# A change to a kernel

A Trainium2 kernel in Tile. Each change is traced through the code before it is run; then its result is given, and at the end why.

## The inputs

From the reference program:

~~~python
kernel_name = 'mk_seq_postln_d2_jaxref_r8_8b5587'
~~~

The reference program's inputs, by name, type and shape:

~~~text
L0_attn_x: float32 [16, 256, 128]
L0_attn_Wq: float32 [128, 128]
L0_attn_Wk: float32 [128, 128]
L0_attn_Wv: float32 [128, 128]
L0_attn_Eq: float32 [129, 8]
L0_attn_Ek: float32 [129, 8]
L0_attn_Ev: float32 [129, 8]
L0_ffn_Wqkv: float32 [6, 128, 3072]
L0_ffn_q_scale: float32 [6, 64]
L0_ffn_k_scale: float32 [6, 64]
L0_ffn_Wo: float32 [6, 1024, 128]
L0_ffn_ln_g: float32 [6, 128]
L0_ffn_ln_b: float32 [6, 128]
L0_ffn_W1: float32 [6, 128, 682]
L0_ffn_b1: float32 [6, 682]
L0_ffn_W2: float32 [6, 341, 128]
L0_ffn_b2: float32 [6, 128]
L1_attn_Wqkv: float32 [128, 384]
L1_attn_bqkv: float32 [384]
L1_attn_Wout: float32 [128, 128]
L1_attn_bout: float32 [128]
L1_ffn_gate_w: float32 [128, 8]
L1_ffn_w1: float32 [8, 128, 64]
L1_ffn_b1: float32 [8, 64]
L1_ffn_w2: float32 [8, 64, 128]
L1_ffn_b2: float32 [8, 128]
~~~

## The kernel

This version passes the check below. Parts that the changes do not touch are left out, as marked.

~~~python
import math
from contextlib import ExitStack
from types import SimpleNamespace
import numpy as np
import concourse.bass as bass
import concourse.tile as tile
from concourse import mybir
from concourse.masks import make_identity
from concourse._compat import with_exitstack
F32 = mybir.dt.float32
AF = mybir.ActivationFunctionType
ALU = mybir.AluOpType
AX = mybir.AxisListType
PSUM = bass.MemoryType.PSUM
DRAM = bass.MemoryType.DRAM
P = 128
NB, S, D = 16, 256, 128
NT = S // P
H, HD = 16, 8
# ... lines 20 to 26 stand in the diff
DI = 341
WIN = 32
QK_SCALE = 8.0
NE, EC = 8, 64
LN_EPS = 1e-5
NEG = -1e30
ENGINES = (
    mybir.EngineType.PE,
    mybir.EngineType.Activation,
    mybir.EngineType.DVE,
    mybir.EngineType.Pool,
)
def shape_constants():
    f = np.float32
    c = {}
    r = np.arange(NREL)[:, None]
# ... lines 43 to 60 stand in the diff
    t = np.arange(S, dtype=f)
    fr = t[:, None] * inv_freq[None, :]
    fr = np.concatenate([fr, fr], -1)
    base = ((half + f(0.4 * DH)) / f(1.4 * DH)).astype(f)
    power = (t - f(S // 2)) / f(WIN // 2)
    scale = np.power(base[None, :], power[:, None]).astype(f)
    scale = np.concatenate([scale, scale], -1)
    inv = (f(1.0) / scale).astype(f)
    sign = np.where(np.arange(DH) < DH // 2, f(-1), f(1))[None, :]
    cos, sin = np.cos(fr).astype(f), np.sin(fr).astype(f) * sign
    rot = np.stack([cos * scale, sin * scale, cos * inv, sin * inv])
    c["rot"] = np.ascontiguousarray(
        rot.reshape(4, NT, P, DH).transpose(2, 0, 1, 3).reshape(P, 4 * NT * DH)
    ).astype(f)
    i = np.arange(P)[:, None]
    j = np.arange(2 * WIN)[None, :]
    seen = (j >= i % WIN) & (j <= i % WIN + WIN)
    c["band1"] = np.where(seen, f(0), f(NEG))
    c["band0"] = np.where(seen & ((i >= WIN) | (j >= WIN)), f(0), f(NEG))
    c["hmask"] = np.tile(np.repeat(np.eye(4, dtype=f), HD, axis=0), (4, 1))
    causal = np.where(np.arange(S)[None, :] <= np.arange(S)[:, None], f(0), f(10000.0))
    c["causal"] = np.ascontiguousarray(
        causal.reshape(NT, P, S).transpose(1, 0, 2).reshape(P, NT * S)
    )
    es = np.zeros((NE, NE // 2, 2, EC), f)
    for e in range(NE):
        es[e, e // 2, e % 2, :] = 1
    c["esel"] = es.reshape(NE, (NE // 2) * 2 * EC)
    low = (np.arange(NE)[None, :] < np.arange(NE)[:, None]).astype(f)
    c["lower"] = np.ascontiguousarray(np.tile(low.reshape(1, -1), (P, 1)))
    return {k: np.ascontiguousarray(v, dtype=f) for k, v in c.items()}
def bcast(ap, shape):
    return ap.to_broadcast(list(shape))
@with_exitstack
def transformer_kernel(ctx: ExitStack, tc: tile.TileContext, I, out: bass.AP):
    nc = tc.nc
    V, A, G, T = nc.vector, nc.scalar, nc.gpsimd, nc.tensor
# ... lines 98 to 105 stand in the diff
        return p2.tile([P, 1024], F32, name="big")
    def small():
        return p1.tile([P, 512], F32, name="small")
    flip = [0]
    def evac(o, i):
        flip[0] += 1
        if flip[0] % 3:
            A.copy(o, i)
        else:
            V.tensor_copy(o, i)
    ident = const.tile([P, P], F32, name="ident")
    make_identity(nc, ident)
    mhalf = const.tile([P, 1], F32, name="mhalf")
    V.memset(mhalf, -0.5)
    xb = [xp.tile([P, NT, D], F32, name=f"xb{b}") for b in range(NB)]
    def inv_sqrt(o, i):
        G.tensor_tensor(o, i, bcast(mhalf, i.shape), ALU.pow)
    def layernorm(o, i):
        st = lnp.tile([P, 6], F32, name="ln_st")
        V.bn_stats(st, i)
        mv = lnp.tile([P, 2], F32, name="ln_mv")
        V.bn_aggr(mv, st)
        ve = lnp.tile([P, 1], F32, name="ln_ve")
        V.tensor_scalar_add(ve, mv[:, 1:2], LN_EPS)
        rs = lnp.tile([P, 1], F32, name="ln_rs")
        inv_sqrt(rs, ve)
        V.tensor_scalar(o, i, mv[:, 0:1], rs, ALU.subtract, ALU.mult)
    def load_weights(i, what):
        if what in "qkv":
            at = "qkv".index(what) * INNER
            t = wq.tile([P, INNER], F32, name=f"w_{what}")
# ... lines 137 to 150 left out
    def load_layer(i):
        return {what: load_weights(i, what) for what in ("q", "k", "v", "o", "w1", "w2")}
    def in_order(first):
        last = {}
        for ins in list(nc.cur_bb.bb.instructions)[first:]:
            if ins.engine not in ENGINES:
                continue
            if ins.engine in last:
                tc.add_manual_dep(
                    ins,
                    last[ins.engine].name,
                    mybir.DependencyInfo(
                        mybir.DependencyClass.NoSync, mybir.DependencyReason.DATA
                    ),
                    reason="order",
                )
            last[ins.engine] = ins
    env = SimpleNamespace(
        big=big,
        small=small,
        evac=evac,
        ident=ident,
        inv_sqrt=inv_sqrt,
        layernorm=layernorm,
        load_layer=load_layer,
# ... lines 176 to 182 stand in the diff
        causal_attention(tc, I, xa, xb, env)
        experts(tc, I, xa, out, env)
# ... lines 185 to 228 stand in the diff
                hi = su.tile([1, HD], F32, name=f"r_{n}hi")
                nc.sync.dma_start(lo, I[f"L0_attn_{n}"][0:P])
                nc.sync.dma_start(hi, I[f"L0_attn_{n}"][P:NREL])
                em[n] = (lo, hi)
            for n in ("c_asc", "c_desc"):
                lo = su.tile([P, NEXT], F32, name=f"r_{n}lo")
                hi = su.tile([1, NEXT], F32, name=f"r_{n}hi")
# ... lines 236 to 281 stand in the diff
            last = NEXT - first - NREL
# ... lines 283 to 505 stand in the diff
    big, small, evac, ident = env.big, env.small, env.evac, env.ident
    HF = DH // 2
    NP = H // 2
    with ExitStack() as octx:
        cst = octx.enter_context(tc.tile_pool(name="w_cst", bufs=1))
        rot = cst.tile([P, 4, NT, DH], F32, name="w_rot")
        nc.sync.dma_start(rot, I["rot"].rearrange("p (a t d) -> p a t d", a=4, t=NT))
# ... lines 513 to 517 left out
        for n in ("q", "k"):
            sc[n] = cst.tile([P, DEPTH, DH], F32, name=f"w_{n}s")
            nc.sync.dma_start(
                sc[n].rearrange("p i d -> p (i d)"),
                I[f"L0_ffn_{n}_scale"].rearrange("i d -> (i d)").partition_broadcast(P),
            )
        b2 = cst.tile([P, DEPTH, D], F32, name="w_b2")
        nc.sync.dma_start(
            b2.rearrange("p i d -> p (i d)"),
            I["L0_ffn_b2"].rearrange("i d -> (i d)").partition_broadcast(P),
# ... lines 528 to 531 left out
        with nc.allow_non_contiguous_dma(reason="small vectors, one element per partition"):
# ... lines 533 to 541 left out
        one = octx.enter_context(tc.tile_pool(name="a_one", bufs=1))
        two = octx.enter_context(tc.tile_pool(name="a_two", bufs=2))
        thr = octx.enter_context(tc.tile_pool(name="a_thr", bufs=3))
        fou = octx.enter_context(tc.tile_pool(name="a_fou", bufs=4))
        NTL = NB * NT
        N = DEPTH * NTL
        weights = [layer0] + [dict() for _ in range(DEPTH - 1)]
        tabs = [None] * DEPTH
        st = [dict() for _ in range(N)]
        xin, xs_of, kT_of, ffn = {}, {}, {}, {}
# ... lines 552 to 581 left out
        def tables(i):
            tabs[i] = {}
            for n, at in (("q", 0), ("k", 2)):
                s_ = sc[n][:, i, :]
# ... lines 586 to 599 left out
        def inputs(m):
            i, b, t = where(m)
            if t == 0:
# ... lines 603 to 605 left out
                xs = thr.tile([P, NT, P + DH], F32, name="a_xs")
# ... lines 607 to 617 left out
        def project(m, j):
# ... lines 619 to 646 left out
        def lengths(m):
            ss = two.tile([P, 2, H], F32, name="a_ss")
# ... lines 649 to 651 left out
        def normalise(m):
            ss = st[m]["ss"]
# ... lines 654 to 659 left out
        def project_v(m):
            i, b, t = where(m)
            xs = xs_of[i, b]
            va = thr.tile([P, 2, NP, DH], F32, name="a_va")
            vb = thr.tile([P, 2, NP, DH], F32, name="a_vb")
            wv = weights[i]["v"].rearrange("p (c e d) -> p c e d", c=NP, e=2)
# ... lines 666 to 688 left out
        def turn(m, j):
            i, b, t = where(m)
            if j == 0:
                dst = two.tile([P, NP, P], F32, name="a_qT")
# ... lines 693 to 733 left out
        def exponentials(m, h0, h1):
            s_ = st[m]
            for h in range(h0, h1):
                A.activation(
                    s_["pr"][:, h],
                    s_["pr"][:, h],
                    AF.Exp,
                    bias=s_["nb"][:, h : h + 1],
                    accum_out=s_["den"][:, h : h + 1],
                )
        def turn_weights(m):
            pT = two.tile([P, NP, P], F32, name="a_pT")
            pr = st[m]["pr"].rearrange("p (c s) k -> p c (s k)", c=NP)
            for c in range(2):
                ps = small().rearrange("p (c s) -> p c s", c=4)
                for k in range(4):
                    T.transpose(ps[:, k, :], pr[:, 4 * c + k, :], ident)
                A.copy(pT[:, 4 * c : 4 * c + 4], ps)
            st[m]["pT"] = pT
# ... lines 753 to 813 left out
        W = 2 * S
# ... lines 815 to 830 left out
            for k, x in enumerate(f["tiles"]):
# ... lines 832 to 912 left out
        first = len(nc.cur_bb.bb.instructions)
# ... lines 914 to 917 left out
        for at in range(N + 9):
# ... lines 919 to 922 left out
def causal_attention(tc, I, xa, xb, env):
    nc = tc.nc
    V, A, G, T = nc.vector, nc.scalar, nc.gpsimd, nc.tensor
    big, small, evac, ident = env.big, env.small, env.evac, env.ident
    layernorm = env.layernorm
    scale = 1.0 / math.sqrt(HD)
    NU = 8
    with ExitStack() as ctx:
        cst = ctx.enter_context(tc.tile_pool(name="c_cst", bufs=1))
        two = ctx.enter_context(tc.tile_pool(name="c_two", bufs=2))
# ... lines 933 to 939 left out
        hmask = cst.tile([P, 4], F32, name="c_hmask")
# ... lines 941 to 945 left out
        bias = cst.tile([P, 2], F32, name="c_bias")
# ... lines 947 to 949 left out
        spread = [cst.tile([P, NT, H, 32], F32, name=f"c_spread{k}") for k in range(3)]
        for v in spread:
            G.memset(v, 0.0)
        st = {}
# ... lines 954 to 957 left out
        def norm(b):
            for t in range(NT):
                layernorm(xb[b][:, t, :], st[b]["y"][:, t, :])
        def turn(b):
            ps = small()
            for t in range(NT):
                T.transpose(ps[:, t * P : (t + 1) * P], xb[b][:, t, :], ident)
            xT = two.tile([P, S], F32, name="c_xT")
            A.copy(xT, ps[:, 0:S])
            st[b]["xT"] = xT
# ... lines 968 to 1006 left out
        def heads(u):
            lc, ap, x = u // 4, u // 2 % 2, u % 2
            return lc, [8 * ap + 4 * k + 2 * x + j for k in range(2) for j in range(2)]
# ... lines 1010 to 1040 left out
        def exponentials(b, u):
            lc, hs = heads(u)
            lg, nb = st[b, u, "lg"]
            for j, h in enumerate(hs):
                A.activation(
                    lg[:, j],
                    lg[:, j],
                    AF.Exp,
                    bias=nb[:, j : j + 1],
                    scale=-1.0,
                    accum_out=st[b, lc]["den"][:, h : h + 1],
                )
        def turn_weights(b, u):
            lc, hs = heads(u)
            lg, _ = st.pop((b, u, "lg"))
            pT = st[b, lc]["pT"]
            for mc in range(NT):
                ps = small().rearrange("p (k j s) -> p k j s", k=2, j=2)
                for j in range(4):
                    T.transpose(ps[:, j // 2, j % 2], lg[:, j, mc * P : (mc + 1) * P], ident)
                h0, x0 = hs[0] // 8 * 8, hs[0] % 4
                o = pT[:, mc, h0 : h0 + 8, :].rearrange("p (k j) s -> p k j s", k=2)
                o = o[:, :, x0 : x0 + 2]
                if mc == 0:
                    A.copy(o, ps)
                else:
                    V.tensor_copy(o, ps)
# ... lines 1068 to 1092 left out
            V.tensor_mul(oT, s_["po"][:, 0:P], rT)
# ... lines 1094 to 1104 left out
        AHEAD = {0: join, 1: norm, 3: turn, 4: project, 5: project_v}
        first = len(nc.cur_bb.bb.instructions)
        for step in AHEAD.values():
            step(0)
        N = NB * NU
        for at in range(N + 9):
# ... lines 1111 to 1126 left out
    V, A, G, T = nc.vector, nc.scalar, nc.gpsimd, nc.tensor
    big, small, evac, ident = env.big, env.small, env.evac, env.ident
    layernorm = env.layernorm
# ... lines 1130 to 1135 left out
        two = ctx.enter_context(tc.tile_pool(name="e_two", bufs=2))
        thr = ctx.enter_context(tc.tile_pool(name="e_thr", bufs=3))
# ... lines 1138 to 1251 left out
    arrays, args = {}, {}
    for name, a in given.items():
        arrays[f"in_{name}_dram"] = a
        args[name] = nc.dram_tensor(
            f"in_{name}_dram", a.shape, mybir.dt.from_np(a.dtype), kind="ExternalInput"
        ).ap()
    shape, dtype = _OUT
# ... lines 1259 to 1265 left out
~~~

## The check

Each version is built for the chip and then run in the instruction-level simulator with its race detector on. The run must end, and the outputs must be finite and agree with the reference within bounds. A version can fail by a data race, a semaphore race, a deadlock, NaN or inf, wrong values, a read of memory that it has not written, or a refusal by the build. The simulator fills memory that was never written with NaN and refuses most reads of bytes that still belong to an earlier tile. Tile gives a tile its slot at its first write; tiles of one tag take their slots in the order in which the code first writes them, while other ready work may be reordered; a deadlock over slots is found when the kernel is built.

## Change 1, to the kernel above

~~~diff
--- before.py
+++ after.py
@@ -20,7 +20,7 @@
 MAXD = 64
 NREL = 2 * MAXD + 1
 NEXT = 2 * S - 1
-NTAB = 2 * S - 16
+NTAB = 2 * P - 4
 DEPTH = 6
 DH = 64
 INNER = H * DH
@@ -43,18 +43,16 @@
     u = np.clip(np.arange(NEXT) - (S - 1), -MAXD, MAXD)[None, :] + MAXD
     c["c_asc"] = (r == u).astype(f)
     c["c_desc"] = np.ascontiguousarray(c["c_asc"][:, ::-1])
-    sel = np.zeros((HD, 16, 16, HD), f)
+    sel = np.zeros((HD, 4, 4, 4, HD), f)
     for d in range(HD):
-        for g in range(16):
-            sel[d, g, g, d] = 1
-    c["sel"] = sel.reshape(HD, 16 * P)
-    ss = np.zeros((16, HD, 8, P), f)
-    for j in range(16):
-        for g in range(8):
-            ss[j, :, g, 16 * g + j] = 1
-    c["sumsel"] = ss.reshape(P, 8 * P)
-    c["seld"] = np.tile(np.eye(HD, dtype=f), (16, 1))
-    c["dmask"] = np.repeat(np.eye(16, dtype=f), HD, axis=0)
+        for g in range(4):
+            sel[d, g, :, g, d] = 1
+    c["sel"] = sel.reshape(HD, 4 * P)
+    pick = np.zeros((4, 4, HD, 4, 4, HD), f)
+    for d in range(HD):
+        for g in range(4):
+            pick[:, :, d, g, g, d] = 1
+    c["pick"] = pick.reshape(P, P)
     c["anti"] = np.ascontiguousarray(np.eye(P, dtype=f)[::-1])
     half = np.arange(0, DH, 2, dtype=f)
     inv_freq = (f(1.0) / np.power(f(10000.0), half / f(DH))).astype(f)
@@ -98,8 +96,6 @@
     const = ctx.enter_context(tc.tile_pool(name="const", bufs=1))
     xp = ctx.enter_context(tc.tile_pool(name="xp", bufs=1))
     lnp = ctx.enter_context(tc.tile_pool(name="lnp", bufs=4))
-    wp = ctx.enter_context(tc.tile_pool(name="wp", bufs=2))
-    wq = ctx.enter_context(tc.tile_pool(name="wq", bufs=1))
     p2 = ctx.enter_context(tc.tile_pool(name="p2", bufs=2, space=PSUM))
     p1 = ctx.enter_context(tc.tile_pool(name="p1", bufs=4, space=PSUM))
     def big():
@@ -176,7 +172,10 @@
         load_weights=load_weights,
         in_order=in_order,
     )
-    layer0 = relative_attention(tc, I, xb, env)
+    relative_attention(tc, I, xb, env)
+    wp = ctx.enter_context(tc.tile_pool(name="wp", bufs=2))
+    wq = ctx.enter_context(tc.tile_pool(name="wq", bufs=1))
+    layer0 = load_layer(0)
     with tc.tile_pool(name="xap", bufs=1) as xap:
         xa = [xap.tile([P, NT, D], F32, name=f"xa{b}") for b in range(NB)]
         local_layers(tc, I, xa, xb, layer0, env)
@@ -185,44 +184,49 @@
 def relative_attention(tc, I, xb, env):
     nc = tc.nc
     V, A, G, T = nc.vector, nc.scalar, nc.gpsimd, nc.tensor
-    big, small, evac, ident = env.big, env.small, env.evac, env.ident
+    big, small, ident = env.big, env.small, env.ident
     layernorm = env.layernorm
     scale = 1.0 / HD**0.5
+    NU = 8
+    C0 = P - 4
+    E0 = MAXD - 4
     with ExitStack() as ctx:
         tab = ctx.enter_context(tc.tile_pool(name="r_tab", bufs=1))
-        xin = ctx.enter_context(tc.tile_pool(name="r_xin", bufs=2))
+        xin = ctx.enter_context(tc.tile_pool(name="r_xin", bufs=3))
         def load_x(b):
             t = xin.tile([P, NT, D], F32, name="r_x")
             nc.sync.dma_start(t, I["L0_attn_x"][b].rearrange("(t p) f -> p t f", p=P))
             return t
-        x_next = load_x(0)
-        wv = tab.tile([P, D], F32, name="r_wv")
-        nc.sync.dma_start(wv, I["L0_attn_Wv"])
-        dmask = tab.tile([P, 16], F32, name="r_dmask")
-        nc.sync.dma_start(dmask, I["dmask"])
-        seld = tab.tile([P, HD], F32, name="r_seld")
-        nc.sync.dma_start(seld, I["seld"])
-        wrep, wpad = {}, {}
+        xs = {0: load_x(0), 1: load_x(1)}
+        w = {}
+        for n in "qkv":
+            w[n] = tab.tile([P, D], F32, name=f"r_w{n}")
+            nc.sync.dma_start(w[n], I[f"L0_attn_W{n}"])
+        mask4 = tab.tile([P, 4], F32, name="r_mask4")
+        nc.sync.dma_start(mask4, I["hmask"])
+        pick = tab.tile([P, 4, 32], F32, name="r_pick")
+        nc.sync.dma_start(pick, I["pick"].rearrange("p (g m) -> p g m", g=4))
+        wrep = {}
+        for n in "qk":
+            wrep[n] = tab.tile([P, H, 4, HD], F32, name=f"r_wrep{n}")
+            G.tensor_copy(
+                wrep[n],
+                bcast(w[n].rearrange("p (h d) -> p h d", h=H).unsqueeze(2), (P, H, 4, HD)),
+            )
         tq = tab.tile([P, NTAB], F32, name="r_tq")
         tk = tab.tile([P, NTAB], F32, name="r_tk")
-        pp = tab.tile([P, NT, S], F32, name="r_pp")
-        tv = tab.tile([P, 384, HD], F32, name="r_tv")
+        tqc = [tab.tile([P, P - 4], F32, name=f"r_tqc{k}") for k in range(2)]
+        tkc = [tab.tile([P, P - 4], F32, name=f"r_tkc{k}") for k in range(2)]
+        eqb = tab.tile([P, 2], F32, name="r_eqb")
+        ekb = tab.tile([P, 2], F32, name="r_ekb")
+        pp = tab.tile([P, P], F32, name="r_pp")
+        ppc = tab.tile([P, MAXD], F32, name="r_ppc")
+        tv = tab.tile([P, P, HD], F32, name="r_tv")
+        tvc = tab.tile([P, MAXD, HD], F32, name="r_tvc")
+        evs = tab.tile([P, NT, HD], F32, name="r_evs")
         with tc.tile_pool(name="r_setup", bufs=1) as su, tc.tile_pool(
             name="r_dram", bufs=1, space=DRAM
         ) as dr:
-            for n, src in (("q", "L0_attn_Wq"), ("k", "L0_attn_Wk")):
-                w = su.tile([P, D], F32, name=f"r_w{n}")
-                nc.sync.dma_start(w, I[src])
-                wrep[n] = tab.tile([P, H, 16, HD], F32, name=f"r_wrep{n}")
-                V.tensor_copy(
-                    wrep[n],
-                    bcast(w.rearrange("p (h d) -> p h d", h=H).unsqueeze(2), (P, H, 16, HD)),
-                )
-                wpad[n] = tab.tile([P, 4, 4, 32], F32, name=f"r_wpad{n}")
-                G.memset(wpad[n], 0.0)
-                G.tensor_copy(
-                    wpad[n][:, :, :, 0:HD], w.rearrange("p (a g d) -> p g a d", a=4, g=4)
-                )
             em, cc = {}, {}
             for n in ("Eq", "Ek"):
                 lo = su.tile([P, HD], F32, name=f"r_{n}lo")
@@ -236,46 +240,52 @@
                 nc.sync.dma_start(lo, I[n][0:P])
                 nc.sync.dma_start(hi, I[n][P:NREL])
                 cc[n] = (lo, hi)
-            sel = su.tile([HD, 16, P], F32, name="r_sel")
-            nc.sync.dma_start(sel, I["sel"].rearrange("d (g m) -> d g m", g=16))
-            sumsel = su.tile([P, 8, P], F32, name="r_sumsel")
-            nc.sync.dma_start(sumsel, I["sumsel"].rearrange("p (g m) -> p g m", g=8))
-            tkq = su.tile([P, NTAB], F32, name="r_tkq")
-            def toeplitz(dst, n, c):
+            sel = su.tile([HD, 4, P], F32, name="r_sel")
+            nc.sync.dma_start(sel, I["sel"].rearrange("d (g m) -> d g m", g=4))
+            ones = su.tile([HD, 1], F32, name="r_ones")
+            V.memset(ones, 1.0)
+            anti = su.tile([P, P], F32, name="r_anti")
+            nc.sync.dma_start(anti, I["anti"])
+            def extended(n, c):
                 ps = small()
                 T.matmul(ps[0:HD, 0:NEXT], lhsT=em[n][0], rhs=cc[c][0], start=True, stop=False)
                 T.matmul(ps[0:HD, 0:NEXT], lhsT=em[n][1], rhs=cc[c][1], start=False, stop=True)
                 ext = su.tile([HD, NEXT], F32, name=f"r_ext{n}{c}")
                 V.tensor_copy(ext, ps[0:HD, 0:NEXT])
+                return ext
+            def toeplitz(dst, ext):
                 ps = small()
-                for j in range(16):
+                for j in range(4):
+                    o = S - 1 - C0 - j
                     T.matmul(
                         ps[:, 0:NTAB],
                         lhsT=sel[:, j, :],
-                        rhs=ext[:, 15 - j : 15 - j + NTAB],
+                        rhs=ext[:, o : o + NTAB],
                         start=(j == 0),
-                        stop=(j == 15),
+                        stop=(j == 3),
                     )
-                V.tensor_copy(dst, ps[:, 0:NTAB])
-            toeplitz(tq, "Eq", "c_asc")
-            toeplitz(tkq, "Ek", "c_asc")
-            toeplitz(tk, "Ek", "c_desc")
-            prod = su.tile([P, NTAB], F32, name="r_prod")
-            V.tensor_mul(prod, tq, tkq)
-            for mc in range(NT):
-                ps = small()
-                for g in range(8):
-                    o = 240 - P * mc - 16 * g
-                    T.matmul(
-                        ps[:, 0:S],
-                        lhsT=sumsel[:, g, :],
-                        rhs=prod[:, o : o + S],
-                        start=(g == 0),
-                        stop=(g == 7),
-                    )
-                V.tensor_copy(pp[:, mc, :], ps[:, 0:S])
-            anti = su.tile([P, P], F32, name="r_anti")
-            nc.sync.dma_start(anti, I["anti"])
+                V.tensor_scalar_mul(dst, ps[:, 0:NTAB], -scale)
+                return ps
+            extq, extk = extended("Eq", "c_asc"), extended("Ek", "c_asc")
+            ps = toeplitz(tq, extq)
+            V.tensor_copy(eqb[:, 0:1], ps[:, 0:1])
+            V.tensor_copy(eqb[:, 1:2], ps[:, NTAB - 1 : NTAB])
+            toeplitz(tk, extended("Ek", "c_desc"))
+            V.tensor_copy(ekb[:, 0:1], tk[:, 0:1])
+            V.tensor_copy(ekb[:, 1:2], tk[:, NTAB - 1 : NTAB])
+            for k in range(2):
+                q0, k0 = (0, P) if k == 0 else (P, 0)
+                qe, ke = (0, NTAB - 1) if k == 0 else (NTAB - 1, 0)
+                V.tensor_scalar_sub(tqc[k], tq[:, q0 : q0 + P - 4], tq[:, qe : qe + 1])
+                V.tensor_scalar_sub(tkc[k], tk[:, k0 : k0 + P - 4], tk[:, ke : ke + 1])
+            prod = su.tile([HD, NEXT], F32, name="r_prod")
+            V.tensor_mul(prod, extq, extk)
+            ps = small()
+            T.matmul(ps[0:1, 0:NEXT], lhsT=ones, rhs=prod, start=True, stop=True)
+            frow = su.tile([1, NEXT], F32, name="r_frow")
+            V.tensor_scalar_mul(frow, ps[0:1, 0:NEXT], -scale)
+            fx = dr.tile([1, NEXT], F32, name="r_fx")
+            nc.sync.dma_start(fx, frow)
             ev = I["L0_attn_Ev"]
             evx = dr.tile([NEXT, HD], F32, name="r_evx")
             first = S - 1 - MAXD
@@ -283,223 +293,432 @@
             nc.sync.dma_start(evx[0:first], bcast(ev[0:1], (first, HD)))
             nc.sync.dma_start(evx[first : first + NREL], ev)
             nc.sync.dma_start(evx[first + NREL : NEXT], bcast(ev[NREL - 1 : NREL], (last, HD)))
-            win = su.tile([P, 384 * HD], F32, name="r_win")
-            nc.sync.dma_start(
-                win, bass.AP(evx.tensor, evx.offset, [[HD, P], [1, 384 * HD]])
-            )
-            tvf = tv.rearrange("p s d -> p (s d)")
-            for i in range(384 * HD // 512):
-                ps = small()
-                T.matmul(
-                    ps, lhsT=anti, rhs=win[:, i * 512 : (i + 1) * 512], start=True, stop=True
-                )
-                V.tensor_copy(tvf[:, i * 512 : (i + 1) * 512], ps)
+            def windows(n, src, d, width, parts):
+                t = su.tile([P, width], F32, name=f"r_win{n}")
+                for p0, p1, o in parts:
+                    nc.sync.dma_start(
+                        t[p0:p1],
+                        bass.AP(
+                            src.tensor, src.offset + d * (o + p0), [[d, p1 - p0], [1, width]]
+                        ),
+                    )
+                return t
+            whole = ((0, P, P),)
+            corner = ((0, MAXD, 2 * P), (MAXD, P, MAXD))
+            fe = su.tile([P, 1], F32, name="r_fe")
+            ee = su.tile([P, HD], F32, name="r_ee")
+            for k in range(2):
+                rows, e = slice(MAXD * k, MAXD * k + MAXD), (NREL - 1) * k
+                u = (NEXT - 1) * k
+                nc.sync.dma_start(fe[rows], fx[0:1, u : u + 1].rearrange("a b -> (a b)").partition_broadcast(MAXD))
+                nc.sync.dma_start(ee[rows], ev[e].partition_broadcast(MAXD))
+                nc.sync.dma_start(evs[:, 1 - k], ev[e].partition_broadcast(P))
+            for dst, n, src, d, width, parts, end in (
+                (tv.rearrange("p s d -> p (s d)"), "v", evx, HD, P * HD, whole, None),
+                (tvc.rearrange("p s d -> p (s d)"), "vc", evx, HD, MAXD * HD, corner, ee),
+                (pp, "p", fx, 1, P, whole, None),
+                (ppc, "pc", fx, 1, MAXD, corner, fe),
+            ):
+                win = windows(n, src, d, width, parts)
+                for i in range(0, width, 512):
+                    n_ = min(512, width - i)
+                    ps = small()
+                    T.matmul(
+                        ps[:, 0:n_], lhsT=anti, rhs=win[:, i : i + n_], start=True, stop=True
+                    )
+                    if end is None:
+                        V.tensor_copy(dst[:, i : i + n_], ps[:, 0:n_])
+                    else:
+                        V.tensor_sub(
+                            dst[:, i : i + n_].rearrange("p (s d) -> p s d", d=d),
+                            ps[:, 0:n_].rearrange("p (s d) -> p s d", d=d),
+                            bcast(end.unsqueeze(1), (P, n_ // d, d)),
+                        )
         one = ctx.enter_context(tc.tile_pool(name="r_one", bufs=1))
         two = ctx.enter_context(tc.tile_pool(name="r_two", bufs=2))
-        layer0 = None
-        for b in range(NB):
-            x = x_next
-            if b + 1 < NB:
-                x_next = load_x(b + 1)
-            if b == 1:
-                layer0 = env.load_layer(0)
+        thr = ctx.enter_context(tc.tile_pool(name="r_thr", bufs=3))
+        spread = [one.tile([P, 2, NT, H, 32], F32, name=f"r_spread{k}") for k in range(2)]
+        rqs = [one.tile([P, H, NT, 2, P], F32, name=f"r_rq{k}") for k in range(2)]
+        for k in range(2):
+            G.memset(spread[k], 0.0)
+            G.memset(rqs[k], 0.0)
+        st = {b: {} for b in range(NB)}
+        def turn(b):
             ps = small()
             for t in range(NT):
-                T.transpose(ps[:, t * P : (t + 1) * P], x[:, t, :], ident)
+                T.transpose(ps[:, t * P : (t + 1) * P], xs[b][:, t, :], ident)
             xT = two.tile([P, S], F32, name="r_xT")
-            V.tensor_copy(xT, ps[:, 0:S])
-            qk = {}
-            for n in ("q", "k"):
-                ps = big().rearrange("p (g s) -> p g s", g=4)
-                for g in range(4):
-                    T.matmul(
-                        ps[:, g, :],
-                        lhsT=wpad[n][:, g].rearrange("p a d -> p (a d)"),
-                        rhs=xT,
-                        start=True,
-                        stop=True,
-                    )
-                qk[n] = one.tile([P, 4, S], F32, name=f"r_{n}P")
-                A.copy(qk[n], ps)
+            A.copy(xT, ps[:, 0:S])
+            st[b]["xT"] = xT
+        def project(b):
+            ps = small()
+            for j, n in enumerate("qk"):
+                T.matmul(
+                    ps[:, j * S : (j + 1) * S], lhsT=w[n], rhs=st[b]["xT"], start=True, stop=True
+                )
+            q = two.tile([P, S], F32, name="r_q")
+            A.copy(q, ps[:, 0:S])
+            k = two.tile([P, S], F32, name="r_k")
+            A.mul(k, ps[:, S : 2 * S], -scale)
+            qe = two.tile([P, S], F32, name="r_qe")
+            for t in range(NT):
+                L = slice(t * P, (t + 1) * P)
+                G.tensor_scalar(qe[:, L], q[:, L], eqb[:, t : t + 1], None, ALU.add)
+            st[b].update(q=q, k=k, qe=qe)
+        def spread_k(b, lc):
+            ks = one.tile([P, 4, 2, P], F32, name=f"r_ks{lc}")
+            k, mc = st[b]["k"], 1 - lc
+            m4 = bcast(mask4.unsqueeze(2), (P, 4, P))
+            G.tensor_mul(ks[:, :, 0], bcast(k[:, lc * P : (lc + 1) * P].unsqueeze(1), (P, 4, P)), m4)
+            ke = two.tile([P, P], F32, name="r_ke")
+            G.tensor_scalar(ke, k[:, mc * P : (mc + 1) * P], ekb[:, mc : mc + 1], None, ALU.add)
+            G.tensor_mul(ks[:, :, 1], bcast(ke.unsqueeze(1), (P, 4, P)), m4)
+            st[b]["ks", lc] = ks
+        def project_v(b):
             ps = small()
             for t in range(NT):
                 T.matmul(
                     ps[:, t * P : (t + 1) * P],
-                    lhsT=xT[:, t * P : (t + 1) * P],
-                    rhs=wv,
+                    lhsT=st[b]["xT"][:, t * P : (t + 1) * P],
+                    rhs=w["v"],
                     start=True,
                     stop=True,
                 )
-            v = one.tile([P, NT, D], F32, name="r_v")
-            A.copy(v.rearrange("p t f -> p (t f)"), ps[:, 0 : NT * D])
-            kd = one.tile([P, H, S], F32, name="r_kd")
-            for h0 in range(0, H, 4):
-                ps = big()
-                for h in range(4):
+            v = spread[b % 2]
+            for t in range(NT):
+                i = ps[:, t * P : (t + 1) * P].rearrange("p (a q d) -> p a q d", a=4, q=4)
+                for kind in range(2):
+                    o = v[:, kind, t]
+                    o = bass.AP(o.tensor, o.offset, [list(o.ap[0]), [128, 4], [40, 4], [1, HD]])
+                    if kind == 0:
+                        V.tensor_copy(o, i)
+                    else:
+                        e = evs[:, t].unsqueeze(1).unsqueeze(1)
+                        V.tensor_add(o, i, bcast(e, (P, 4, 4, HD)))
+            st[b]["v"] = v
+        def rows_of(s_, r):
+            return r if s_ else r ^ 2
+        def diagonal(b, n):
+            ps = big()
+            xT = st[b]["xT"]
+            for h in range(H):
+                for r in range(4):
+                    c0, c1 = rows_of(0, r), rows_of(1, r)
+                    xr = bass.AP(
+                        xT.tensor,
+                        xT.offset + 16 * c0,
+                        [list(xT.ap[0]), [P, NT], [MAXD + 16 * (c1 - c0), 2], [1, 16]],
+                    )
                     T.matmul(
-                        ps[:, h * S : (h + 1) * S],
-                        lhsT=wrep["k"][:, h0 + h].rearrange("p j d -> p (j d)"),
-                        rhs=xT,
+                        ps[32 * r : 32 * r + 32, 64 * h : 64 * h + 64],
+                        lhsT=wrep[n][:, h].rearrange("p j d -> p (j d)"),
+                        rhs=xr,
                         start=True,
                         stop=True,
                     )
-                V.tensor_mul(
-                    kd[:, h0 : h0 + 4, :].rearrange("p h (g j) -> p (h g) j", j=16),
-                    ps.rearrange("p (a j) -> p a j", j=16),
-                    bcast(dmask.unsqueeze(1), (P, 64, 16)),
-                )
-            for lc in range(NT):
-                L = slice(lc * P, (lc + 1) * P)
-                qd = one.tile([P, H, P], F32, name="r_qd")
-                for h0 in range(0, H, 8):
-                    ps = big()
-                    for h in range(8):
+            d = one.tile([P, H, NT, 2, 4, 4], F32, name="r_d")
+            V.tensor_mul(
+                d.rearrange("p h t s g i -> p (h t s g) i"),
+                ps.rearrange("p (a i) -> p a i", i=4),
+                bcast(mask4.unsqueeze(1), (P, 256, 4)),
+            )
+            st[b]["d", n] = d
+        def chunk(table, d, c):
+            ps = big()
+            for g in range(4):
+                for x in range(2):
+                    at = 8 * c + 4 * x + g
+                    s_ = at // 16
+                    r = rows_of(s_, at // 4 % 4)
+                    o = C0 - 4 * at
+                    rows = slice(32 * r, 32 * r + 32)
+                    T.matmul(
+                        ps[:, 512 * x + 128 * g : 512 * x + 128 * g + 128],
+                        lhsT=table[rows, o : o + P],
+                        rhs=d[rows].rearrange("p h t s g i -> p (h t) s g i")[:, :, s_, g, :],
+                        start=True,
+                        stop=True,
+                    )
+            return ps
+        def corners(tables, d, halves, upper, phase):
+            ps = big()
+            for g in range(4):
+                for x in range(2):
+                    at = 8 * phase + 4 * x + g
+                    for k in range(2):
+                        t, s_ = halves[k]
+                        r = rows_of(s_, at // 4)
+                        rows = slice(32 * r, 32 * r + 32)
+                        o0 = 64 * (k ^ upper)
                         T.matmul(
-                            ps[:, h * P : (h + 1) * P],
-                            lhsT=wrep["q"][:, h0 + h].rearrange("p j d -> p (j d)"),
-                            rhs=xT[:, L],
+                            ps[o0 : o0 + 64, 512 * x + 64 * g : 512 * x + 64 * g + 64],
+                            lhsT=tables[k][rows, E0 - 4 * at : E0 - 4 * at + 64],
+                            rhs=d[rows, :, t, s_, g, :],
                             start=True,
                             stop=True,
                         )
-                    V.tensor_mul(
-                        qd[:, h0 : h0 + 8, :].rearrange("p h (g j) -> p (h g) j", j=16),
-                        ps.rearrange("p (a j) -> p a j", j=16),
-                        bcast(dmask.unsqueeze(1), (P, 64, 16)),
+            return ps.rearrange("p (x c) -> p x c", x=2)[:, :, 0:256].rearrange(
+                "p x (g h i) -> p x g h i", g=4, i=4
+            )
+        def rq_chunk(b, c):
+            ps = chunk(tq, st[b]["d", "k"], c)
+            o = rqs[b % 2].rearrange("p h t k m -> p (h t) k m")[:, :, 0, 32 * c : 32 * c + 32]
+            A.copy(
+                o.rearrange("p a (g i) -> p g a i", i=4),
+                ps.rearrange("p (g a i) -> p g a i", g=8, i=4),
+            )
+        def rq_corners(b, phase):
+            ps = corners(tqc, st[b]["d", "k"], ((1, 0), (0, 1)), 1, phase)
+            for t in range(NT):
+                rows = slice(MAXD * (1 - t), MAXD * (1 - t) + MAXD)
+                m0 = MAXD * t + 32 * phase
+                A.copy(
+                    rqs[b % 2][rows, :, t, 1, m0 : m0 + 32].rearrange(
+                        "p h (x g i) -> p x g h i", x=2, i=4
+                    ),
+                    ps[rows],
+                )
+        def rk_chunk(b, c):
+            if c == 0:
+                st[b]["rk"] = one.tile([P, H, NT, P], F32, name="r_rk")
+            ps = chunk(tk, st[b]["d", "q"], c)
+            o = st[b]["rk"].rearrange("p h t l -> p (h t) l")[:, :, 32 * c : 32 * c + 32]
+            V.tensor_add(
+                o.rearrange("p a (g i) -> p g a i", i=4),
+                ps.rearrange("p (g a i) -> p g a i", g=8, i=4),
+                bcast(
+                    pp[:, 32 * c : 32 * c + 32].rearrange("p (g i) -> p g i", i=4).unsqueeze(2),
+                    (P, 8, 2 * H, 4),
+                ),
+            )
+        def rk_corners(b, phase):
+            ps = corners(tkc, st[b]["d", "q"], ((0, 1), (1, 0)), 0, phase)
+            if phase == 0:
+                st[b]["rkc"] = one.tile([P, H, MAXD], F32, name="r_rkc")
+            m = slice(32 * phase, 32 * phase + 32)
+            pc = ppc[:, m].rearrange("p (x g i) -> p x g i", x=2, i=4).unsqueeze(3)
+            V.tensor_add(
+                st[b]["rkc"][:, :, m].rearrange("p h (x g i) -> p x g h i", x=2, i=4),
+                ps,
+                bcast(pc, (P, 2, 4, H, 4)),
+            )
+        def heads(u):
+            lc, ap, x = u // 4, u // 2 % 2, u % 2
+            return lc, [8 * ap + 4 * k + 2 * x + j for k in range(2) for j in range(2)]
+        def weights(b, u):
+            lc, hs = heads(u)
+            s_ = st[b]
+            if u % 4 == 0:
+                den = two.tile([P, H], F32, name="r_den")
+                pT = two.tile([P, 2, H, P], F32, name="r_pT")
+                st[b, lc] = {"den": den, "pT": pT}
+            L = slice(lc * P, (lc + 1) * P)
+            ps = big().rearrange("p (k j o s) -> p k j o s", k=2, j=2, o=2)
+            def content(o):
+                for k in range(2):
+                    a, x = hs[2 * k] // 4, hs[2 * k] % 4
+                    r = slice(32 * a, 32 * a + 32)
+                    T.matmul(
+                        ps[:, k, :, o],
+                        lhsT=s_["qe" if o else "q"][r, L],
+                        rhs=s_["ks", lc][r, x : x + 2, o, :],
+                        start=(o == 1),
+                        stop=(o == 0),
                     )
-                rk = one.tile([P, NT, H, P], F32, name="r_rk")
-                for mc in range(NT):
-                    for g0 in range(0, 8, 4):
-                        ps = big().rearrange("p (g h j) -> p g h j", g=4, h=H)
-                        for g in range(4):
-                            lg = 8 * lc + g0 + g
-                            o = P * mc - 16 * lg + 240
+            content(1)
+            for j, h in enumerate(hs):
+                T.matmul(
+                    ps[:, j // 2, j % 2, 0],
+                    lhsT=s_["rk"][:, h, lc, :],
+                    rhs=ident,
+                    is_transpose=True,
+                    start=False,
+                    stop=False,
+                )
+            l0, m0 = MAXD * (1 - lc), MAXD * lc
+            m = slice(m0, m0 + MAXD)
+            for j, h in enumerate(hs):
+                T.matmul(
+                    ps[l0 : l0 + MAXD, j // 2, j % 2, 1, m],
+                    lhsT=s_["rkc"][m, h, :],
+                    rhs=ident[m, m],
+                    start=False,
+                    stop=False,
+                )
+            content(0)
+            lg = thr.tile([P, 4, S], F32, name="r_lg")
+            nb = thr.tile([P, 4], F32, name="r_nb")
+            for j, h in enumerate(hs):
+                V.tensor_tensor_reduce(
+                    lg[:, j],
+                    ps[:, j // 2, j % 2].rearrange("p o s -> p (o s)"),
+                    rqs[b % 2][:, h, lc].rearrange("p o s -> p (o s)"),
+                    1.0,
+                    3e38,
+                    ALU.add,
+                    ALU.min,
+                    nb[:, j : j + 1],
+                )
+            st[b, u, "lg"] = lg, nb
+        def exponentials(b, u):
+            lc, hs = heads(u)
+            lg, nb = st[b, u, "lg"]
+            for j, h in enumerate(hs):
+                A.activation(
+                    lg[:, j],
+                    lg[:, j],
+                    AF.Exp,
+                    bias=nb[:, j : j + 1],
+                    scale=-1.0,
+                    accum_out=st[b, lc]["den"][:, h : h + 1],
+                )
+        def turn_weights(b, u):
+            lc, hs = heads(u)
+            lg, _ = st.pop((b, u, "lg"))
+            pT = st[b, lc]["pT"]
+            h0, x0 = hs[0] // 8 * 8, hs[0] % 4
+            for o in range(2):
+                ps = small().rearrange("p (k j s) -> p k j s", k=2, j=2)
+                for j in range(4):
+                    T.transpose(ps[:, j // 2, j % 2], lg[:, j, o * P : (o + 1) * P], ident)
+                to = pT[:, o, h0 : h0 + 8, :].rearrange("p (k j) s -> p k j s", k=2)
+                to = to[:, :, x0 : x0 + 2]
+                if o == 0 or u % 2:
+                    A.copy(to, ps)
+                else:
+                    V.tensor_copy(to, ps)
+        def positions(b, lc):
+            s_ = st[b, lc]
+            ps = small()
+            for g in range(8):
+                for r in range(4):
+                    l = 32 * r + 4 * g
+                    T.matmul(
+                        ps[32 * r : 32 * r + 32, 64 * g : 64 * g + 64],
+                        lhsT=tv[:, l : l + 4].rearrange("p i d -> p (i d)"),
+                        rhs=s_["pT"][:, 0, :, l : l + 4],
+                        start=(g == 0),
+                        stop=(g == 7 and r // 2 == lc),
+                    )
+            m = slice(MAXD * lc, MAXD * lc + MAXD)
+            for g in range(8):
+                for r in range(2):
+                    l = 32 * r + 4 * g
+                    r_ = r + 2 * (1 - lc)
+                    lr = l + MAXD * (1 - lc)
+                    T.matmul(
+                        ps[32 * r_ : 32 * r_ + 32, 64 * g : 64 * g + 64],
+                        lhsT=tvc[m, l : l + 4].rearrange("p i d -> p (i d)"),
+                        rhs=s_["pT"][m, 1, :, lr : lr + 4],
+                        start=False,
+                        stop=(g == 7),
+                    )
+            z = two.tile([P, 8, H, 4], F32, name="r_z")
+            V.tensor_mul(
+                z.rearrange("p g h i -> p (g h) i"),
+                ps.rearrange("p (a i) -> p a i", i=4),
+                bcast(mask4.unsqueeze(1), (P, P, 4)),
+            )
+            s_["z"] = z
+        def values(b, lc):
+            s_ = st[b, lc]
+            po = small()
+            for q in range(4):
+                for o in range(2):
+                    for a in range(4):
+                        h = 4 * a + q
+                        for r in range(4):
                             T.matmul(
-                                ps[:, g],
-                                lhsT=tk[:, o : o + P],
-                                rhs=qd[:, :, 16 * (g0 + g) : 16 * (g0 + g + 1)],
-                                start=True,
-                                stop=True,
+                                po[32 * r : 32 * r + 32, 32 * a : 32 * a + 32],
+                                lhsT=st[b]["v"][:, o, lc ^ o, h, :],
+                                rhs=s_["pT"][:, o, h, 32 * r : 32 * r + 32],
+                                start=(q == 0 and o == 0 and a == 0),
+                                stop=False,
                             )
-                        ls = lc * P + 16 * g0
-                        V.tensor_add(
-                            rk[:, mc, :, 16 * g0 : 16 * g0 + 64].rearrange(
-                                "p h (g j) -> p g h j", j=16
-                            ),
-                            ps,
-                            bcast(
-                                pp[:, mc, ls : ls + 64]
-                                .rearrange("p (g j) -> p g j", j=16)
-                                .unsqueeze(2),
-                                (P, 4, H, 16),
-                            ),
-                        )
-                rq = one.tile([P, H, S], F32, name="r_rq")
-                for g0 in range(0, 16, 4):
-                    ps = big().rearrange("p (g h j) -> p g h j", g=4, h=H)
-                    for g in range(4):
-                        o = P * lc - 16 * (g0 + g) + 240
-                        T.matmul(
-                            ps[:, g],
-                            lhsT=tq[:, o : o + P],
-                            rhs=kd[:, :, 16 * (g0 + g) : 16 * (g0 + g + 1)],
-                            start=True,
-                            stop=True,
-                        )
-                    A.copy(
-                        rq[:, :, 16 * g0 : 16 * g0 + 64].rearrange("p h (g j) -> p g h j", j=16),
-                        ps,
+            for q in range(4):
+                for r in range(4):
+                    rows = slice(32 * r, 32 * r + 32)
+                    T.matmul(
+                        po[rows, 0:P],
+                        lhsT=pick[rows, q, :],
+                        rhs=s_["z"][rows].rearrange("p g (a q) i -> p q a g i", q=4)[:, q],
+                        start=False,
+                        stop=(q == 3),
                     )
-                pT = one.tile([P, NT, H, P], F32, name="r_pT")
-                den = two.tile([P, H], F32, name="r_den")
-                def logits(a):
-                    hs = slice(4 * a, 4 * a + 4)
-                    ps = big().rearrange("p (g s) -> p g s", g=4)
-                    for g in range(4):
-                        T.matmul(
-                            ps[:, g, :],
-                            lhsT=qk["q"][32 * a : 32 * a + HD, g, L],
-                            rhs=qk["k"][32 * a : 32 * a + HD, g, :],
-                            start=True,
-                            stop=True,
-                        )
-                    lg = two.tile([P, 4, S], F32, name="r_lg")
-                    V.tensor_add(lg, ps, rq[:, hs, :])
-                    ps = big().rearrange("p (g s) -> p g s", g=4)
-                    for g in range(4):
-                        for mc in range(NT):
-                            T.transpose(
-                                ps[:, g, mc * P : (mc + 1) * P], rk[:, mc, 4 * a + g, :], ident
-                            )
-                    V.tensor_add(lg, ps, lg)
-                    mx = two.tile([P, 4], F32, name="r_mx")
-                    V.tensor_reduce(mx, lg, AX.X, ALU.max, negate=True)
-                    nb = two.tile([P, 4], F32, name="r_nb")
-                    V.tensor_scalar_mul(nb, mx, scale)
-                    pr = two.tile([P, 4, S], F32, name="r_pr")
-                    for g in range(4):
-                        A.activation(
-                            pr[:, g, :],
-                            lg[:, g, :],
-                            AF.Exp,
-                            bias=nb[:, g : g + 1],
-                            scale=scale,
-                            accum_out=den[:, 4 * a + g : 4 * a + g + 1],
-                        )
-                    return pr
-                prs = {}
-                for a in range(5):
-                    if a < 4:
-                        prs[a] = logits(a)
-                    if a:
-                        for mc in range(NT):
-                            ps = small().rearrange("p (g s) -> p g s", g=4)
-                            for g in range(4):
-                                T.transpose(
-                                    ps[:, g, :], prs[a - 1][:, g, mc * P : (mc + 1) * P], ident
-                                )
-                            A.copy(pT[:, mc, 4 * a - 4 : 4 * a, :], ps)
-                z = one.tile([P, H, P], F32, name="r_z")
-                for g0 in range(0, 8, 4):
-                    ps = big().rearrange("p (g h j) -> p g h j", g=4, h=H)
-                    for g in range(4):
-                        for mc in range(NT):
-                            s0 = 16 * (8 * lc + g0 + g) - P * mc + P
-                            T.matmul(
-                                ps[:, g],
-                                lhsT=tv[:, s0 : s0 + 16, :].rearrange("p s d -> p (s d)"),
-                                rhs=pT[:, mc, :, 16 * (g0 + g) : 16 * (g0 + g + 1)],
-                                start=(mc == 0),
-                                stop=(mc == NT - 1),
-                            )
-                    V.tensor_mul(
-                        z[:, :, 16 * g0 : 16 * g0 + 64].rearrange("p h (g j) -> p g h j", j=16),
-                        ps,
-                        bcast(dmask.unsqueeze(1).unsqueeze(1), (P, 4, H, 16)),
-                    )
-                ps = small()
-                for h in range(H):
-                    o = ps[:, h * HD : (h + 1) * HD]
-                    for mc in range(NT):
-                        T.matmul(
-                            o,
-                            lhsT=pT[:, mc, h, :],
-                            rhs=v[:, mc, h * HD : (h + 1) * HD],
-                            start=(mc == 0),
-                            stop=False,
-                        )
-                    T.matmul(o, lhsT=z[:, h, :], rhs=seld, start=False, stop=True)
-                rd = two.tile([P, H], F32, name="r_rd")
-                V.reciprocal(rd, den)
-                y = two.tile([P, H, HD], F32, name="r_y")
-                V.tensor_mul(
-                    y,
-                    ps[:, 0:D].rearrange("p (h d) -> p h d", h=H),
-                    bcast(rd.unsqueeze(2), (P, H, HD)),
-                )
-                yf = y.rearrange("p h d -> p (h d)")
-                V.tensor_add(yf, yf, x[:, lc, :])
-                layernorm(xb[b][:, lc, :], yf)
-        return layer0
+            y = two.tile([P, H, HD], F32, name="r_y")
+            V.transpose(y.rearrange("p h d -> p (h d)"), po[:, 0:P])
+            rd = two.tile([P, H], F32, name="r_rd")
+            V.reciprocal(rd, s_["den"])
+            G.tensor_mul(y, y, bcast(rd.unsqueeze(2), (P, H, HD)))
+            yf = y.rearrange("p h d -> p (h d)")
+            G.tensor_add(yf, yf, xs[b][:, lc, :])
+            s_["y"] = yf
+        def norm(b, lc):
+            layernorm(xb[b][:, lc, :], st.pop((b, lc))["y"])
+        AHEAD = {
+            1: [(project,)],
+            2: [(diagonal, "k")],
+            3: [(project_v,), (spread_k, 0)],
+            4: [(rq_chunk, 0)],
+            5: [(rq_chunk, 1), (rq_chunk, 2)],
+            6: [(rq_chunk, 3)],
+            7: [(diagonal, "q")],
+        }
+        BEHIND = {2: positions, 3: values, 4: norm}
+        first = len(nc.cur_bb.bb.instructions)
+        N = NB * NU
+        turn(0)
+        for u in AHEAD:
+            if u == 6:
+                rq_corners(0, 0)
+            for step, *args in AHEAD[u]:
+                step(0, *args)
+            if u == 7:
+                rq_corners(0, 1)
+        for at in range(N + 5):
+            b, u = divmod(at, NU)
+            live = b < NB
+            if u == 0:
+                if b:
+                    exponentials(b - 1, 7)
+                if live:
+                    rk_chunk(b, 0)
+                    rk_chunk(b, 1)
+                if b:
+                    values(b - 1, 0)
+                if live:
+                    rk_chunk(b, 2)
+                    rk_chunk(b, 3)
+                    rk_corners(b, 0)
+                if b:
+                    turn_weights(b - 1, 6)
+                if b + 1 < NB:
+                    turn(b + 1)
+                if live:
+                    rk_corners(b, 1)
+                    spread_k(b, 1)
+                if b:
+                    norm(b - 1, 0)
+            if live:
+                weights(b, u)
+            if u == 6 and b + 1 < NB:
+                rq_corners(b + 1, 0)
+            if u and 0 <= at - 2 < N:
+                turn_weights(*divmod(at - 2, NU))
+            if u and at - 1 < N:
+                exponentials(*divmod(at - 1, NU))
+            if u == 6 and b + 1 < NB:
+                rq_corners(b + 1, 1)
+            if u in BEHIND and b:
+                BEHIND[u](b - 1, 1)
+            if u == 4 and b + 2 < NB:
+                xs[b + 2] = load_x(b + 2)
+            if u == 7 and live:
+                positions(b, 0)
+            if b + 1 < NB:
+                for step, *args in AHEAD.get(u, ()):
+                    step(b + 1, *args)
+        env.in_order(first)
 def local_layers(tc, I, xa, xb, layer0, env):
     nc = tc.nc
     V, A, G, T = nc.vector, nc.scalar, nc.gpsimd, nc.tensor
~~~

### Trace

1. Hunks in order.
 - `NTAB` goes from 496 to 252.
 - Constants: new `sel` (8 x 512) and `pick` (128 x 128); `sumsel`, `seld`, `dmask` go.
 - Pools `wp`/`wq` open after `relative_attention`, and `load_layer(0)` moves there.
 - Setup: `tq`, `tk`, corner tables `tqc`/`tkc`, end values `eqb`/`ekb`, DRAM row `fx`, windows `tv`/`tvc`/`pp`/`ppc`, `evs`.
 - The body becomes a pipeline over `at` with `in_order(first)`; tags `r_d`, `r_ks0/1`, `r_rk`, `r_rkc` (one slot), `r_pT`, `r_z` (two), `r_lg` (three); PSUM `big` 2x2 banks, `small` 4x1.

2. Moved pools. `load_weights` reads `wq` as a closure variable; its first call is `layer0 = load_layer(0)`, after both assignments. Closed.

3. SBUF in bytes, 32 B padding.
 - const 544, xp 16384, lnp 512.
 - r_tab: 1536+32+512+4096+2048+2048+64+512+256+4096+2048+64 = 17312. r_xin 3072.
 - r_one: spread 16384, rqs 65536, ks 8192, d 4096, rk 16384, rkc 4096 = 114688.
 - r_two: 2 x (1024+3072+512+64+16384+2048+512+64) = 47360. r_thr: 3 x 4128 = 12384.
 - Sum 212256 against about 208 KiB, the usable figure the Trainium skill gives. It fits by about 600 bytes, with `wp`/`wq` not yet open. The setup pool closes before r_one opens.

4. Toeplitz indices. `o = S - 1 - C0 - j` = 131-j, last column 131+252 = 383 <= 511. So table[(r,j,d), n] = ext[131-j+n]. In `chunk`, `o = C0 - 4*at` runs 124..0, and o+128 <= 252. At n = 124-4at+m the index is 255+m-(4at+j), as the old code had. `eqb` column 0 is ext[131-j], offset -124 or lower (clipped low); column 1 is offset 124..127 (clipped high). `ekb` comes from the reversed table, so column 0 is the high end, which `ke` with mc=0 (l>m) needs. Signs: tables, k and `frow` carry -scale; `eqb` is read raw from `ps`. Consistent.

5. Corners. `E0 - 4*at` is 60..0, plus 64 gives at most 124, the table width. rq, k=0: l=64+n, m=128+m' needs 191+n-m'; the table gives 131+60 = 191. k=1 gives 131+128+60 = 319, as needed. Output rows 64*(k^1) match `rows = MAXD*(1-t)`. rk is the mirror and matches `ident[m, m]`. Windows: corner part one is 256+p, reversed to 319-n+x; part two starts at 64+64 = 128, giving 191-n+x. `fe`/`ee` hold the low end in rows 0..63 and the high end above, matching.

6. `diagonal`: r=0 has c0=2, c1=0, step 64-32 = 32, so columns 32 and 64; r=2 gives 0 and 96. `rows_of` is its own inverse, so `chunk` finds block at//4%4. Each (r,h) writes its own 64 columns with start=True and no accumulation.

7. Can two row tiles hit one bank x quadrant? In `chunk`, bank x holds at//4 = 2c+x, hence one r. In `corners`, each bank and half has one r. In `content`, k picks the bank. `pick` uses row tile r into quadrant r. One place remains: in `weights` the `rkc` matmul (K=64, rows 0..63 or 64..127) precedes `content(0)` (K=32 on rows 32a) in one bank, and the rows may be disjoint. The Trainium skill measures the collision between row tiles of one tiling mode; these differ in tile size, which it does not cover. Left as a risk.

8. Accumulation bits in `weights`. `content(1)` has start=True, clearing the bank and setting the o=1 columns. The fp32 `is_transpose` matmul finds o=0 bits clear, overwrites and sets them (the Trainium skill says an fp32 transpose does set them). `content(0)` then adds; `rkc` adds to o=1. In `positions`, start at g=0 for each r clears quadrant r once; the rest overwrite, then corners add on quadrants 2(1-lc)+r. In `values`, start falls on the first q,o,a of each r. `tensor_tensor_reduce` takes the minimum, and exp(-lg+nb) peaks at 1. Sound.

9. `values` layout: block (r,a) holds rows 8q+d and columns l', so the 32x32 `V.transpose` gives y[32r+l', 32a+8q+d]. `spread` offset 128a+40q is head 4a+q at columns 8q, the rest zeroed by `memset`. `pick` sums the four masked i rows into 8q+d. Correct.

10. One slot for `r_d`: the prologue at u=7 runs `diagonal(0,"q")` and only then `rq_corners(0, 1)`, which still reads d "k". Deadlock? The q write is `V.tensor_mul`, which waits for PE's corner matmuls. Those sit behind the diagonal matmuls on PE, use the other `big` slot (freed by the ScalarE copy of `rq_chunk(0,3)`) and need nothing from that multiply. So PE runs on, k is released, V continues. No cycle. In the loop, `rq_corners(b+1,1)` and `rq_chunk` 3 are at u=6, before u=7; d "q" is last read at u=0, before the next k at u=2.

11. Other slots. `r_lg`: at weights(at), at-1 and at-2 are live, three in all. pT(b+1,0) is first written at u=2, pT(b,0) last read at u=0; pT(b+1,1) at u=6, pT(b,1) read at u=3. `r_ks0` is rewritten at u=3 after `weights(b,3)`; `r_ks1` at u=0 after weights(b-1,7). spread[(b+1)%2] is written at u=3 after `values(b-1,1)`. x(b+2) loads at u=4, x(b-1) last read at u=3. Last trip at=132 runs `norm(15,1)`; `turn_weights(15,7)` is at 129. All closed.

12. Operand legality. GpSimd takes only SBUF operands. In `rk_corners`, `V.tensor_add` has four free dims as written, but each pattern folds to at most three on its own: output (x g),h,i; PSUM x,(g h i); `pc` (x g),0,i. Whether the builder folds them is not shown. The `fe` load, one element per partition, is outside `allow_non_contiguous_dma`, though its last step is 1. Neither shows a definite refusal.

13. Weighing. No certain fault. The riskiest new access is the late read of d "k" in the prologue, closed by `rq_corners` needing nothing from the `V.tensor_mul` that writes d "q". Residual risks: builder refusal (step 12, or the margin of about 600 bytes), then the row-tile overlap of step 7. The forecast is a pass.

Verdict before the run: it passes the check (chance of passing: 72 in 100).

### Result

The version passed the check. It also gave the right result on a Trainium2 chip.

## Why change 1 passed

A near version failed with a data race:

~~~text
PsumBankConflict: PSUM bank conflict (core 0): PE WRITE(big_533) and the earlier PE WRITE(big_533) both use PSUM bank 2, partitions 64-95, and nothing orders them: the earlier instruction is PE instruction #264 and engine PE is only synchronized with PE instructions through #242. PSUM collision: two Tensor Engine matmuls from different row tiles (stationary operands at SBUF partitions 32 and 0, tiling mode 32x64) write the same PSUM bank quadrant (partitions 64-127 and 64-127) without ordering. The PE array runs different row tiles of one tiling mode concurrently; on trn2 this is NRT error 1004 (PSUM_COLLISION) at 4 or more fp32 columns per matmul and silently wrong sums at 1-2 columns.
[cut]
~~~

From that version to this one (the hunks that bear on the fault; 3 others are left out):

~~~diff
--- before.py
+++ after.py
@@ -432,19 +441,24 @@
                     )
             return ps
-        def corners(ps, tables, d, halves, upper, phase):
+        def corners(tables, d, halves, upper, phase):
+            ps = big()
             for g in range(4):
-                for r in range(4):
-                    k = (r + phase) % 2
-                    t, s_ = halves[k]
-                    at = 4 * r + g
-                    rows = slice(32 * r, 32 * r + 32)
-                    o0 = 64 * (k ^ upper)
-                    T.matmul(
-                        ps[o0 : o0 + 64, 64 * at : 64 * at + 64],
-                        lhsT=tables[k][rows, E0 - 4 * at : E0 - 4 * at + 64],
-                        rhs=d[rows, :, t, s_, g, :],
-                        start=True,
-                        stop=True,
-                    )
+                for x in range(2):
+                    at = 8 * phase + 4 * x + g
+                    for k in range(2):
+                        t, s_ = halves[k]
+                        r = rows_of(s_, at // 4)
+                        rows = slice(32 * r, 32 * r + 32)
+                        o0 = 64 * (k ^ upper)
+                        T.matmul(
+                            ps[o0 : o0 + 64, 512 * x + 64 * g : 512 * x + 64 * g + 64],
+                            lhsT=tables[k][rows, E0 - 4 * at : E0 - 4 * at + 64],
+                            rhs=d[rows, :, t, s_, g, :],
+                            start=True,
+                            stop=True,
+                        )
+            return ps.rearrange("p (x c) -> p x c", x=2)[:, :, 0:256].rearrange(
+                "p x (g h i) -> p x g h i", g=4, i=4
+            )
         def rq_chunk(b, c):
             ps = chunk(tq, st[b]["d", "k"], c)
@@ -455,16 +469,14 @@
             )
         def rq_corners(b, phase):
-            if phase == 0:
-                st[b]["rqc"] = big()
-            ps = st[b]["rqc"]
-            corners(ps, tqc, st[b]["d", "k"], ((1, 0), (0, 1)), 1, phase)
-            if phase == 1:
-                for t in range(NT):
-                    rows = slice(MAXD * (1 - t), MAXD * (1 - t) + MAXD)
-                    o = rqs[b % 2][rows, :, t, 1, MAXD * t : MAXD * t + MAXD]
-                    A.copy(
-                        o.rearrange("p h (g i) -> p g h i", i=4),
-                        ps[rows].rearrange("p (g h i) -> p g h i", g=16, i=4),
-                    )
+            ps = corners(tqc, st[b]["d", "k"], ((1, 0), (0, 1)), 1, phase)
+            for t in range(NT):
+                rows = slice(MAXD * (1 - t), MAXD * (1 - t) + MAXD)
+                m0 = MAXD * t + 32 * phase
+                A.copy(
+                    rqs[b % 2][rows, :, t, 1, m0 : m0 + 32].rearrange(
+                        "p h (x g i) -> p x g h i", x=2, i=4
+                    ),
+                    ps[rows],
+                )
         def rk_chunk(b, c):
             if c == 0:
@@ -481,18 +493,14 @@
             )
         def rk_corners(b, phase):
+            ps = corners(tkc, st[b]["d", "q"], ((0, 1), (1, 0)), 0, phase)
             if phase == 0:
-                st[b]["rkc_ps"] = big()
-            ps = st[b]["rkc_ps"]
-            corners(ps, tkc, st[b]["d", "q"], ((0, 1), (1, 0)), 0, phase)
-            if phase == 1:
-                rkc = one.tile([P, H, MAXD], F32, name="r_rkc")
-                V.tensor_add(
-                    rkc.rearrange("p h (g i) -> p g h i", i=4),
-                    ps.rearrange("p (g h i) -> p g h i", g=16, i=4),
-                    bcast(
-                        ppc.rearrange("p (g i) -> p g i", i=4).unsqueeze(2), (P, 16, H, 4)
-                    ),
-                )
-                st[b]["rkc"] = rkc
+                st[b]["rkc"] = one.tile([P, H, MAXD], F32, name="r_rkc")
+            m = slice(32 * phase, 32 * phase + 32)
+            pc = ppc[:, m].rearrange("p (x g i) -> p x g i", x=2, i=4).unsqueeze(3)
+            V.tensor_add(
+                st[b]["rkc"][:, :, m].rearrange("p h (x g i) -> p x g h i", x=2, i=4),
+                ps,
+                bcast(pc, (P, 2, 4, H, 4)),
+            )
         def heads(u):
             lc, ap, x = u // 4, u // 2 % 2, u % 2
~~~

It could most easily have broken in `corners`, where 32-row stationary slices write 64-partition halves of a PSUM bank.

The deciding rule stands in both the message and the Trainium skill's PSUM page: two TensorE writes from different row tiles of one tiling mode may not share a bank and quadrant unordered.

Here `at = 8 * phase + 4 * x + g` gives `at // 4 = 2 * phase + x`. Bank `x` therefore has one `r` per `k`, and `k` selects the 64-partition half through `o0`. Each phase takes its own tile with `ps = big()`, and evacuates it.

The near version kept one tile over both phases, with `k = (r + phase) % 2` and column `64 * at`, `at = 4 * r + g`. Rows `r` = 0 and 1 share the first bank. In `rq_corners` (`upper` 1), phase 0 sends `r` = 0 to partitions 64-127 and phase 1 sends `r` = 1 there. The message names stationary partitions 32 and 0, mode 32x64 and that half. The call is likely `rk_corners`, which meets the same pair in the opposite order.

The trace in hindsight. Step 7 decided it: "In `corners`, each bank and half has one r." Step 13 named another access, the prologue's read of d "k", as riskiest; the near version's fault sits in `corners`, which step 7 had already closed. The result settles the build doubts of step 12 and the margin of about 600 bytes of step 3, for this build. Step 7's `rkc`-then-`content(0)` doubt ended without a reported conflict and with a right result on the chip, which shows this kernel's run only. Step 2 rests partly on left-out lines, since no printed line uses `wp`.

To carry over. When small matmuls are packed into row tiles, tabulate stationary start partition against bank and quadrant over every phase that writes the same PSUM tile, not within one phase only.
